# A change to a kernel

A Trainium2 kernel in raw Bass. Each change is traced through the code before it is run; then its result is given, and at the end why.

## The inputs

From the reference program:

~~~python
kernel_name = 'mk_vit_tower_d1_tok_img1024_r4_f052ff'
~~~

The reference program's inputs, by name, type and shape:

~~~text
x: float32 [16, 3, 96, 96]
L0_tok_W: float32 [768, 256]
L0_tok_b: float32 [256]
L0_tok_cls_token: float32 [1, 1, 256]
L0_tok_pos_embedding: float32 [1, 37, 256]
L0_tok_gamma: float32 [256]
L0_tok_beta: float32 [256]
L0_attn_key: float32 [512, 2, 256]
L0_attn_value: float32 [512, 2, 256]
L0_attn_mag_q: float32 []
L0_attn_dir_q: float32 [256, 256]
L0_attn_A_q: float32 [8, 256]
L0_attn_B_q: float32 [256, 8]
L0_attn_bias_q: float32 [256]
L0_attn_mag_v: float32 []
L0_attn_dir_v: float32 [256, 256]
L0_attn_A_v: float32 [8, 256]
L0_attn_B_v: float32 [256, 8]
L0_attn_bias_v: float32 [256]
L0_attn_k_w: float32 [256, 256]
L0_attn_k_b: float32 [256]
L0_attn_out_w: float32 [256, 256]
L0_attn_out_b: float32 [256]
L0_ffn_scale: float32 [256]
L0_ffn_gate_w: float32 [16, 256]
L0_ffn_gate_b: float32 [16]
L0_ffn_mlp1_w: float32 [16, 512, 256]
L0_ffn_mlp1_b: float32 [16, 512]
L0_ffn_mlp2_w: float32 [16, 256, 256]
L0_ffn_mlp2_b: float32 [16, 256]
~~~

## The kernel

This version passes the check below. Parts that the changes do not touch are left out, as marked.

~~~python
import concourse.bass as bass
from concourse import mybir
from contextlib import ExitStack
P = 128
IMGS, CH, SIDE, PATCH = 16, 3, 96, 16
GRID = SIDE // PATCH
POS = GRID * GRID + 1
TOK = POS * IMGS
D_IN = CH * PATCH * PATCH
E = 256
HEADS, HD = 16, 16
RANK = 8
EXPERTS, TOPK, INNER = 16, 4, 256
KC = E // P
KD = D_IN // P
PPT = P // IMGS
HPC = P // HD
TILES = [(t * P, min(P, TOK - t * P)) for t in range((TOK + P - 1) // P)]
NT = len(TILES)
HALF = TOK // 2
ADD_ROWS = POS + 2
EPS = 1e-5
ALPHA, LIMIT = 1.702, 7.0
W1_AT, W2_AT = 0, KC * 2 * INNER
B1_AT = W2_AT + KC * E
PIECES = [0, 352, 704, W2_AT, B1_AT]
W_COLS = B1_AT + 4
UNITS = 4
EARLY = (HALF + P - 1) // P
PADW = P - HD
FRESH, QKV, ATTN, ROUTE, TURN = range(5)
RING = 4
LAG = 4
def build(nc, x_t, w_tok, add_rows, add_sel, proj, dora, rows, cols, mags, gate, gate_b, b2, experts, consts, out):
    fp32, fp32r = mybir.dt.float32, mybir.dt.float32r
    ALU = mybir.AluOpType
    ACT = mybir.ActivationFunctionType
    AX = mybir.AxisListType.X
    r_dram = nc.dram_tensor("route_scratch", [EXPERTS, TOK], fp32, kind="Internal").ap()
    with ExitStack() as ctx:
        def sb(name, shape, dt=fp32):
            return ctx.enter_context(nc.sbuf_tensor(name, shape, dt))
        def sem(name):
            return ctx.enter_context(nc.semaphore(name))
        xt = sb("xt", [P, KD * TOK])
        wt = sb("wt", [P, KD, E])
        addr = sb("addr", [ADD_ROWS, E])
        addsel = sb("addsel", [ADD_ROWS, TOK])
        pw = sb("pw", [P, 4, KC, E])
        dr = sb("dr", [RANK, 4, E])
        rowb = sb("rowb", [P, 4, E])
        colb = sb("colb", [P, 3, KC])
        mag = sb("mag", [P, 2])
        gw = sb("gw", [P, KC, EXPERTS])
        gb = sb("gb", [1, EXPERTS])
        b2s = sb("b2s", [EXPERTS, E])
        cst = sb("cst", [P, 2 * P + HPC])
        ident, ones, mask = cst[:, 0:P], cst[:, P:2 * P], cst[:, 2 * P:2 * P + HPC]
        phalf = sb("phalf", [P, 2])
        wqv = sb("wqv", [P, 2, KC, E])
        ss = sb("ss", [P, 2])
        sst = sb("sst", [P, 2])
        nrm = sb("nrm", [P, 2])
        nrme = sb("nrme", [P, 2])
        nrmi = sb("nrmi", [P, 2])
        dsc = sb("dsc", [P, 2])
# ... lines 67 to 82 left out
        ex = sb("ex", [P, 2, E])
# ... lines 84 to 113 left out
        def ring_of(at, n):
            return ring[:, at * HALF:(at + n) * HALF].rearrange("p (b n) -> p b n", b=n)
        xg, sg, sr, li, sw = (ring_of(i * RING, RING) for i in range(5))
        lc, xs = ring_of(5 * RING, 2), ring_of(5 * RING + 2, 2)
        res = xt[:, 0:KC * TOK].rearrange("p (k n) -> p k n", k=KC)
        bank = [ctx.enter_context(nc.psum_tensor(f"bank{i}", [P, 512], fp32)) for i in range(8)]
        in_w = sem("in_w")
        in_x = [sem(f"in_x{t}") for t in range(NT)]
        in_add, in_dora, in_small, in_gate = sem("in_add"), sem("in_dora"), sem("in_small"), sem("in_gate")
        in_qv, in_ko = sem("in_qv"), sem("in_ko")
# ... lines 124 to 127 left out
        dve_c = sem("dve_chain")
        pool_c = sem("pool_chain")
        set_up = sem("set_up")
        dora_mm, dora_w, dora_sq, dora_sum, dora_tot, dora_nrm, dora_s = (
            sem(n) for n in ("dora_mm", "dora_w", "dora_sq", "dora_sum", "dora_tot", "dora_nrm", "dora_s"))
        emb, hg_done, h1_done, hb_done = sem("emb"), sem("hg_done"), sem("h1_done"), sem("hb_done")
        var = [sem(f"var{i}") for i in range(3)]
# ... lines 135 to 151 left out
        def acc(c, hf):
            return bank[4 + 2 * c + hf][:, 0:HALF]
        def in_flight(step):
            return [step - lag if 0 <= step - lag < NT else None for lag in (FRESH, QKV, ATTN, ROUTE, TURN)]
        def groups(t):
            pn = TILES[t][1] // IMGS
            return [(c, j, min(4, pn - j)) for c in range(KC) for j in range(0, pn, 4)]
        group_at = [sum(len(groups(i)) for i in range(t)) for t in range(NT + 1)]
        O_BANK = bank[2]
        A_BANK = bank[3]
        E_BANK = bank[4]
        T_BANK = bank[5]
        Q_BANK = bank[6]
        P_BANK = bank[7]
# ... lines 166 to 171 left out
        block = ctx.enter_context(nc.Block())
        @block.sync
        def _(sp):
            sp.dma_start(wt[:, :, :], w_tok.rearrange("(k p) n -> p k n", p=P)).then_inc(in_w, 16)
            psrc = proj.rearrange("m (k p) n -> p m k n", p=P)
            for t, (at, n_) in enumerate(TILES):
                sp.dma_start(xt[:, KD * at:KD * (at + n_)], x_t[:, KD * at:KD * (at + n_)]).then_inc(in_x[t], 16)
                if t == 0:
                    for m in range(2):
                        sp.dma_start(pw[:, m], psrc[:, m]).then_inc(in_qv, 16)
                    for m in range(2, 4):
                        sp.dma_start(pw[:, m], psrc[:, m]).then_inc(in_ko, 16)
            def load_expert(e, s):
                sp.dma_start(we[:, s, :], experts[bass.ds(e, 1), :, :].rearrange("a p n -> (a p) n")).then_inc(w_in[s], 16)
            def load_route(e, s, hf):
                cols = slice(hf * HALF, (hf + 1) * HALF)
                sp.dma_start(rb[:, s, cols], r_dram[bass.ds(e, 1), cols].to_broadcast([P, HALF])).then_inc(rb_in[s][hf], 16)
            for s in range(2):
                load_expert(s, s)
            for hf in range(2):
                cols = slice(hf * HALF, (hf + 1) * HALF)
                sp.wait_ge(rt_done, (EARLY, NT)[hf])
                sp.dma_start(r_dram[:, cols], rt[:, cols]).then_inc(r_out, 16)
                sp.wait_ge(r_out, 16 * (hf + 1))
                for s in range(2):
                    load_route(s, s, hf)
            with sp.Fori(1, EXPERTS // 2) as i:
                for s in range(2):
                    sp.wait_ge(w_lo, i * (2 * UNITS) + UNITS * (s - 1))
                    sp.wait_ge(bb_done, i * 2 + s - 1)
                    load_expert(i * 2 + s, s)
                    sp.wait_ge(sr_done, i * (2 * UNITS) + UNITS * (s - 1))
                    for hf in range(2):
                        load_route(i * 2 + s, s, hf)
            for hf in range(2):
                sp.wait_ge(res_dve, hf + 1)
                sp.wait_ge(res_act, hf + 1)
                sp.dma_start(out.rearrange("(k p) n -> p k n", p=P)[:, :, hf * HALF:(hf + 1) * HALF],
                             res[:, :, hf * HALF:(hf + 1) * HALF]).then_inc(y_out, 16)
            sp.wait_ge(y_out, 32)
        @block.gpsimd
        def _(pool):
            n = [0]
            def link(ins):
                n[0] += 1
                ins.then_inc(pool_c, 1)
                pool.wait_ge(pool_c, n[0])
# ... lines 219 to 221 left out
            def inv_root(l, t, w):
                n_ = TILES[t][1]
                pool.wait_ge(var[l], t + 1)
                nc.gpsimd.tensor_tensor(rs[0:n_, l, t, 0:w], ve[0:n_, l, t, 0:w], phalf[0:n_, 0:1].to_broadcast([n_, w]),
                                        ALU.pow).then_inc(rstd[l], 1)
            def sum_base(t):
                n_ = TILES[t][1]
                pool.wait_ge(rstd[2], t + 1)
                link(nc.gpsimd.tensor_scalar(ln[0:n_, t % 2, :], h2[0:n_, t % 2, :], mv[0:n_, 2, t, 0:1], rs[0:n_, 2, t, 0:1],
                                             ALU.subtract, ALU.mult))
                nc.gpsimd.tensor_tensor(hx[0:n_, t, :], h2[0:n_, t % 2, :], ln[0:n_, t % 2, :], ALU.add).then_inc(hx_done, 1)
            def split_tokens(t):
                at, n_ = TILES[t]
                pool.wait_ge(thi_done, t + 1)
                nc.gpsimd.tensor_tensor(tlo[:, :, at:at + n_], tt[:, :, at:at + n_], thi[:, :, at:at + n_],
                                        ALU.subtract).then_inc(tlo_done, 1)
            def add_out_b(t):
                n_ = TILES[t][1]
                pool.wait_ge(h1_done, t + 1)
                nc.gpsimd.tensor_tensor(hb[0:n_, t % 4, :], h1[0:n_, t % 2, :], rowb[0:n_, 3, :], ALU.add).then_inc(hb_done, 1)
            def spread_q(t):
                at, n_ = TILES[t]
                pn, pos = n_ // IMGS, at // IMGS
                pool.wait_ge(q_done, t + 1)
                nc.gpsimd.tensor_tensor(
                    qbd[:, 1, pos:pos + pn, :, :],
                    qt[:, t % 2, 1, 0:n_].rearrange("p (n q) -> p n q", q=IMGS).unsqueeze(2).to_broadcast([P, pn, HPC, IMGS]),
                    mask.unsqueeze(1).unsqueeze(3).to_broadcast([P, pn, HPC, IMGS]), ALU.mult).then_inc(qbd_pool, 1)
            def split_lo(s, j, n):
                pool.wait_ge(w_hi, n)
                a, b = PIECES[j], PIECES[j + 1]
                nc.gpsimd.tensor_tensor(wlo[:, s, a:b], we[:, s, a:b], whi[:, s, a:b], ALU.subtract).then_inc(w_lo, 1)
            for step in range(NT + ATTN):
                fresh, qkv, _, route_t, _ = in_flight(step)
                if route_t is not None:
                    inv_root(2, route_t, 2)
# ... lines 258 to 262 left out
                    spread_q(qkv)
                if fresh is not None:
                    inv_root(1, fresh, 1)
                if step == 0:
                    pool.wait_ge(dora_tot, 1)
                    nc.gpsimd.tensor_tensor(nrm[:, :], sst[:, :], phalf[:, 1:2].to_broadcast([P, 2]),
                                            ALU.pow).then_inc(dora_nrm, 1)
                if fresh is not None:
                    add_out_b(fresh)
                if 2 <= step < 2 + UNITS:
                    split_lo(0, step - 2, step - 1)
            inv_root(2, NT - 1, 2)
            split_tokens(NT - 1)
            sum_base(NT - 1)
            def unit(at, u, split):
                b, s, hf = u % RING, u // UNITS, (u % UNITS) // 2
                if u % 2 == 0:
                    pool.wait_ge(rb_in[s][hf], (at + 1) * 16)
                pool.wait_ge(sg_done, at * (2 * UNITS) + u + 1)
                nc.gpsimd.tensor_tensor(sr[:, b, :], sg[:, b, :], rb[:, s, hf * HALF:(hf + 1) * HALF],
                                        ALU.mult).then_inc(sr_done, 1)
                if split:
                    split_lo(1 - s, u % UNITS, at * (2 * UNITS) + u + UNITS + 1)
# ... lines 286 to 289 left out
                unit(EXPERTS // 2 - 1, u, u < UNITS)
        @block.scalar
        def _(act):
            act.dma_start(dr[:, :, :], dora).then_inc(in_dora, 16)
            for dst, src in ((addr, add_rows), (addsel, add_sel)):
                act.dma_start(dst[:, :], src).then_inc(in_add, 16)
            act.dma_start(rowb[:, :, :], rows.rearrange("(a m) n -> a m n", a=1).to_broadcast([P, 4, E])).then_inc(in_small, 16)
            act.dma_start(cst[:, :], consts).then_inc(in_small, 16)
            act.dma_start(colb[:, :, :], cols).then_inc(in_small, 16)
            act.dma_start(mag[:, :], mags.to_broadcast([P, 2])).then_inc(in_small, 16)
            act.dma_start(gw[:, :, :], gate).then_inc(in_gate, 16)
            act.dma_start(gb[:, :], gate_b).then_inc(in_gate, 16)
            act.dma_start(b2s[:, :], b2).then_inc(in_gate, 16)
            for m in range(2):
                act.wait_ge(dora_w, m + 1)
                if m:
                    act.wait_ge(dora_sq, 1)
                nc.scalar.activation(ex[:, :, :].rearrange("p k n -> p (k n)"), wqv[:, m, :, :].rearrange("p k n -> p (k n)"), ACT.Square,
                                     accum_out=ss[:, m:m + 1]).then_inc(dora_sq, 1)
            act.wait_ge(in_small, 16 * 4)
            def copy_route(t):
                at, n_ = TILES[t]
                act.wait_ge(rt_mm, t + 1)
                nc.scalar.copy(rt[:, at:at + n_], P_BANK[0:EXPERTS, 0:n_]).then_inc(rt_done, 1)
            def exp_scores(t):
                w = KC * TILES[t][1]
                act.wait_ge(s_sub, group_at[t + 1])
                nc.scalar.activation(ex[:, t % 2, 0:w], sd[:, t % 2, 0:w], ACT.Exp, scale=HD ** -0.5).then_inc(s_exp, 1)
            def scale_tokens(t):
                at, n_ = TILES[t]
                act.wait_ge(tt_mm, t + 1)
                for c in range(KC):
                    ins = nc.scalar.activation(tt[:, c, at:at + n_], T_BANK[:, c * n_:(c + 1) * n_], ACT.Copy,
                                               scale=colb[:, 2, c:c + 1])
                ins.then_inc(tt_done, 1)
                for c in range(KC):
                    ins = nc.scalar.activation(thi[:, c, at:at + n_], T_BANK[:, c * n_:(c + 1) * n_], ACT.Copy,
                                               scale=colb[:, 2, c:c + 1])
                ins.then_inc(thi_done, 1)
            def spread_p(t):
                n_ = TILES[t][1]
                act.wait_ge(pt_mm, t + 1)
                if t:
                    act.wait_ge(o_mm, t)
                for j in range(n_ // IMGS):
                    ins = nc.scalar.activation(ptb[0:n_, 0:HPC, j, :], P_BANK[0:n_, 0:P].rearrange("p (h q) -> p h q", h=HPC),
                                               ACT.Copy, scale=mask[0:n_, j:j + 1])
                ins.then_inc(pt_act, 1)
            def bias_qk(t):
                at, n_ = TILES[t]
                act.wait_ge(dora_s, 1)
# ... lines 341 to 353 left out
            def copy_out(t):
                n_ = TILES[t][1]
                act.wait_ge(o_mm, t + 1)
                nc.scalar.copy(ot[:, t % 2, :, 0:n_], O_BANK[:, 0:KC * P].rearrange("p (k n) -> p k n", k=KC)[:, :, 0:n_]
                               ).then_inc(ot_done, 1)
            def copy_normed(t):
                n_ = TILES[t][1]
                act.wait_ge(x2t_mm, t + 1)
                nc.scalar.copy(x2t[:, t % 2, :, 0:n_], T_BANK[:, 0:KC * n_].rearrange("p (k n) -> p k n", k=KC)
                               ).then_inc(x2t_done, 1)
            def exp_gate(t):
                n_ = TILES[t][1]
                act.wait_ge(g_sub, t + 1)
                nc.scalar.activation(ge[0:n_, t, :], gd[0:n_, t, :], ACT.Exp).then_inc(g_exp, 1)
            def split_hi(s, j):
                a, b = PIECES[j], PIECES[j + 1]
                nc.scalar.copy(whi[:, s, a:b], we[:, s, a:b]).then_inc(w_hi, 1)
# ... lines 371 to 385 left out
            def round_s(at, u):
                act.wait_ge(sw_done, at * (2 * UNITS) + u + 1)
                nc.scalar.copy(shi[:, u % RING, :], sw[:, u % RING, :]).then_inc(hi_done, 1)
            for step in range(NT + ATTN):
                fresh, qkv, attn, route_t, turned = in_flight(step)
                if turned is not None:
                    copy_route(turned)
                if attn is not None:
                    exp_scores(attn)
                if route_t is not None:
                    scale_tokens(route_t)
                if attn is not None:
                    spread_p(attn)
                if qkv is not None:
                    bias_qk(qkv)
                if route_t is not None:
                    exp_gate(route_t)
                if attn is not None:
                    copy_out(attn)
                if fresh is not None:
                    copy_normed(fresh)
                if 2 <= step < 2 + UNITS:
                    if step == 2:
                        act.wait_ge(w_in[0], 16)
                    split_hi(0, step - 2)
            copy_route(NT - 2)
            lin(0, 0)
            scale_tokens(NT - 1)
# ... lines 414 to 437 left out
        def _(dve):
            n = [0]
            def link(ins):
                n[0] += 1
                ins.then_inc(dve_c, 1)
                dve.wait_ge(dve_c, n[0])
# ... lines 444 to 464 left out
            def embed_stats(t):
                n_ = TILES[t][1]
                dve.wait_ge(emb, t + 1)
                stats(0, t, E_BANK[0:n_, 0:E]).then_inc(var[0], 1)
                nc.vector.scalar_tensor_tensor(out=hg[0:n_, t % 2, :], in0=E_BANK[0:n_, 0:E], scalar=mv[0:n_, 0, t, 0:1],
                                               in1=rowb[0:n_, 0, :], op0=ALU.subtract, op1=ALU.mult).then_inc(hg_done, 1)
            def embed_norm(t):
                n_ = TILES[t][1]
                dve.wait_ge(hg_done, t + 1)
                dve.wait_ge(rstd[0], t + 1)
                nc.vector.scalar_tensor_tensor(out=h1[0:n_, t % 2, :], in0=hg[0:n_, t % 2, :], scalar=rs[0:n_, 0, t, 0:1],
                                               in1=rowb[0:n_, 1, :], op0=ALU.mult, op1=ALU.add).then_inc(h1_done, 1)
                dve.wait_ge(h1_done, t + 1)
                stats(1, t, h1[0:n_, t % 2, :]).then_inc(var[1], 1)
            def attn_norm(t):
                n_ = TILES[t][1]
                dve.wait_ge(rstd[1], t + 1)
                nc.vector.tensor_scalar(x2[0:n_, t % 2, :], h1[0:n_, t % 2, :], mv[0:n_, 1, t, 0:1], rs[0:n_, 1, t, 0:1],
                                        ALU.subtract, ALU.mult).then_inc(x2_done, 1)
            def score_group(t, i):
                c, j, nj = groups(t)[i]
                k, pn = group_at[t] + i, TILES[t][1] // IMGS
                g0 = c * pn + j
                sc = bank[k % 2][:, 0:nj * P].rearrange("p (j w) -> p j w", w=P)[:, :, PADW:P]
                dve.wait_ge(s_mm, k + 1)
                link(nc.vector.tensor_reduce(mx[:, t, g0:g0 + nj], sc, AX, ALU.max))
                nc.vector.tensor_tensor(sd[:, t % 2, g0 * IMGS:(g0 + nj) * IMGS].rearrange("p (g k) -> p g k", k=IMGS), sc,
                                        mx[:, t, g0:g0 + nj].unsqueeze(2).to_broadcast([P, nj, IMGS]),
                                        ALU.subtract).then_inc(s_sub, 1)
            def softmax_end(t):
                gn = KC * (TILES[t][1] // IMGS)
                e3 = ex[:, t % 2, 0:gn * IMGS].rearrange("p (g k) -> p g k", k=IMGS)
                dve.wait_ge(s_exp, t + 1)
                link(nc.vector.tensor_reduce(sm[:, t, 0:gn], e3, AX, ALU.add))
                link(nc.vector.reciprocal(smi[:, t, 0:gn], sm[:, t, 0:gn]))
                nc.vector.tensor_tensor(pr[:, t % 2, 0:gn * IMGS].rearrange("p (g k) -> p g k", k=IMGS), e3,
                                        smi[:, t, 0:gn].unsqueeze(2).to_broadcast([P, gn, IMGS]),
                                        ALU.mult).then_inc(p_done, 1)
# ... lines 503 to 522 left out
            def spread_p(t):
                n_ = TILES[t][1]
                pn = n_ // IMGS
                dve.wait_ge(pt_mm, t + 1)
                nc.vector.tensor_tensor(
                    ptb[0:n_, HPC:HEADS, 0:pn, :],
                    A_BANK[0:n_, 0:P].rearrange("p (h q) -> p h q", h=HPC).unsqueeze(2).to_broadcast([n_, HPC, pn, IMGS]),
                    mask[0:n_, 0:pn].unsqueeze(1).unsqueeze(3).to_broadcast([n_, HPC, pn, IMGS]), ALU.mult).then_inc(pt_dve, 1)
# ... lines 531 to 544 left out
            def spread_q(t):
                at, n_ = TILES[t]
                pn, pos = n_ // IMGS, at // IMGS
                dve.wait_ge(q_done, t + 1)
                nc.vector.tensor_tensor(
                    qbd[:, 0, pos:pos + pn, :, :],
                    qt[:, t % 2, 0, 0:n_].rearrange("p (n q) -> p n q", q=IMGS).unsqueeze(2).to_broadcast([P, pn, HPC, IMGS]),
                    mask.unsqueeze(1).unsqueeze(3).to_broadcast([P, pn, HPC, IMGS]), ALU.mult).then_inc(qbd_dve, 1)
            def biases(s):
                nc.vector.tensor_copy(bb[:, s, 0:2], we[:, s, B1_AT:B1_AT + 2])
                nc.vector.tensor_scalar_add(bb[:, s, 2:4], we[:, s, B1_AT + 2:B1_AT + 4], 1.0).then_inc(bb_done, 1)
            def first(at, u, more):
# ... lines 557 to 560 left out
                nc.vector.tensor_scalar(xg[:, b, :], bank[2 * (u % 2)][:, 0:HALF], bb[:, s, j:j + 1], LIMIT,
                                        ALU.add, ALU.min).then_inc(xg_done, 1)
                if more and u % UNITS == 1:
                    next_in(dve, at, s)
                    biases(1 - s)
            def second(at, u):
                b = u % RING
                dve.wait_ge(sr_done, at * (2 * UNITS) + u + 1)
                nc.vector.tensor_scalar(lc[:, b % 2, :], li[:, b, :], LIMIT + 1, LIMIT + 1, ALU.max, ALU.min)
                nc.vector.tensor_tensor(xs[:, b % 2, :], xg[:, b, :], sr[:, b, :], ALU.mult).then_inc(xs_done, 1)
                dve.wait_ge(xs_done, at * (2 * UNITS) + u + 1)
                nc.vector.tensor_tensor(sw[:, b, :], xs[:, b % 2, :], lc[:, b % 2, :], ALU.mult).then_inc(sw_done, 1)
            def third(at, u):
                dve.wait_ge(hi_done, at * (2 * UNITS) + u + 1)
                nc.vector.tensor_tensor(slo[:, u % RING, :], sw[:, u % RING, :], shi[:, u % RING, :],
                                        ALU.subtract).then_inc(lo_done, 1)
            dve.wait_ge(in_small, 16 * 4)
            dve.wait_ge(set_up, 4)
            for step in range(NT + ATTN):
                fresh, qkv, attn, route_t, _ = in_flight(step)
                count = len(groups(attn)) if attn is not None else 0
                if route_t is not None:
                    residual(route_t)
                for i in range(0, min(2, count)):
                    score_group(attn, i)
                if route_t is not None:
                    ffn_norm(route_t)
                for i in range(2, count):
                    score_group(attn, i)
                if attn is not None:
                    softmax_end(attn)
                if fresh is not None:
                    embed_stats(fresh)
                if step == 0:
                    for m in range(2):
                        dve.wait_ge(in_qv, 32)
                        dve.wait_ge(dora_mm, m + 1)
                        nc.vector.tensor_tensor(wqv[:, m, :, :], pw[:, m, :, :],
                                                bank[6 + m][:, 0:KC * E].rearrange("p (k n) -> p k n", k=KC),
                                                ALU.add).then_inc(dora_w, 1)
                if attn is not None:
                    spread_p(attn)
                if fresh is not None:
                    embed_norm(fresh)
                if qkv is not None:
                    spread_q(qkv)
                if fresh is not None:
                    attn_norm(fresh)
                if step == 0:
                    dve.wait_ge(dora_sum, 1)
                    nc.vector.tensor_copy(sst[:, :], bank[3][:, 0:2]).then_inc(dora_tot, 1)
                    dve.wait_ge(dora_nrm, 1)
                    link(nc.vector.tensor_scalar_add(nrme[:, :], nrm[:, :], 1e-8))
                    link(nc.vector.reciprocal(nrmi[:, :], nrme[:, :]))
                    nc.vector.tensor_tensor(dsc[:, :], nrmi[:, :], mag[:, :], ALU.mult).then_inc(dora_s, 1)
                    dve.wait_ge(dora_s, 1)
                if route_t is not None:
                    choose(route_t)
                    weigh(route_t)
# ... lines 620 to 650 left out
        @block.tensor
        def _(pe):
            mm = nc.tensor.matmul
            pe.wait_ge(in_dora, 16)
            for m in range(2):
                for k in range(KC):
                    ins = mm(bank[6 + m][:, k * E:(k + 1) * E], dr[:, 2 * m, k * P:(k + 1) * P], dr[:, 2 * m + 1, :],
                             start=(k == 0), stop=True, skip_group_check=True)
                ins.then_inc(dora_mm, 1)
            pe.wait_ge(in_add, 32)
            pe.wait_ge(in_w, 16)
            def turn(dst, src, n_, done):
                for c in range(KC):
                    ins = nc.tensor.transpose(dst[:, c * n_:(c + 1) * n_], src[:, c * P:(c + 1) * P], ident[0:n_, 0:n_])
                ins.then_inc(done, 1)
            def embed(t):
                at, n_ = TILES[t]
                pe.wait_ge(in_x[t], 16)
                if t:
                    pe.wait_ge(hg_done, t)
                if t >= 2:
                    pe.wait_ge(v_done, t - 1)
                o = E_BANK[0:n_, 0:E]
                mm(o, addsel[:, at:at + n_], addr[:, :], start=True, stop=False)
                for k in range(KD):
                    ins = mm(o, xt[:, KD * at + k * n_:KD * at + (k + 1) * n_], wt[:, k, :], start=False, stop=(k == KD - 1))
                ins.then_inc(emb, 1)
            def turn_attn(t):
                n_ = TILES[t][1]
                pe.wait_ge(x2_done, t + 1)
                if t == 0:
                    pe.wait_ge(in_small, 16 * 4)
                if t:
                    pe.wait_ge(x2t_done, t)
                if t >= ROUTE:
                    pe.wait_ge(thi_done, t - ROUTE + 1)
                turn(T_BANK, x2[0:n_, t % 2, :], n_, x2t_mm)
            def turn_ffn(t):
                n_ = TILES[t][1]
                pe.wait_ge(tn_done, t + 1)
                pe.wait_ge(x2t_done, min(t + ROUTE, NT))
                if t:
                    pe.wait_ge(thi_done, t)
                turn(T_BANK, tn[0:n_, t % 2, :], n_, tt_mm)
            def queries_keys(t):
                pe.wait_ge(x2t_done, t + 1)
                if t:
                    pe.wait_ge(qk_done, t)
                else:
                    pe.wait_ge(dora_w, 2)
                    pe.wait_ge(in_ko, 32)
                for i, w in enumerate((wqv[:, 0], pw[:, 2])):
                    for c in range(KC):
                        o = (i * KC + c) * P
                        for k in range(KC):
                            ins = mm(Q_BANK[:, o:o + P], w[:, k, c * P:(c + 1) * P], x2t[:, t % 2, k, :],
                                     start=(k == 0), stop=(k == KC - 1))
                ins.then_inc(qk_mm, 1)
            def values_mm(t):
                n_ = TILES[t][1]
                pe.wait_ge(hg_done, min(t + 2, NT))
                for k in range(KC):
                    ins = mm(E_BANK[0:n_, 0:E], x2t[:, t % 2, k, 0:n_], wqv[:, 1, k, :], start=(k == 0), stop=(k == KC - 1))
                ins.then_inc(v_mm, 1)
# ... lines 715 to 730 left out
            def turn_p(t):
                n_ = TILES[t][1]
                pe.wait_ge(p_done, t + 1)
                if t:
                    pe.wait_ge(h2_done, t)
                if t >= TURN - ATTN:
                    pe.wait_ge(rt_done, t - (TURN - ATTN) + 1)
                for c, o in enumerate((P_BANK, A_BANK)):
                    ins = nc.tensor.transpose(o[0:n_, 0:P], pr[:, t % 2, c * n_:(c + 1) * n_], ident)
                ins.then_inc(pt_mm, 1)
            def mix(t):
                n_ = TILES[t][1]
                pe.wait_ge(v_done, t + 1)
                if t:
                    pe.wait_ge(ot_done, t)
                for c, spread in enumerate((pt_act, pt_dve)):
                    pe.wait_ge(spread, t + 1)
                    for h in range(HPC):
                        ins = mm(O_BANK[:, c * P:(c + 1) * P], vbd[0:n_, c, h * P:(h + 1) * P],
                                 ptb[0:n_, c * HPC + h, :, :].rearrange("p n q -> p (n q)"),
                                 start=(h == 0), stop=(h == HPC - 1))
                ins.then_inc(o_mm, 1)
            def project(t):
                n_ = TILES[t][1]
                pe.wait_ge(ot_done, t + 1)
                for k in range(KC):
                    ins = mm(A_BANK[0:n_, 0:E], ot[:, t % 2, k, 0:n_], pw[:, 3, k, :], start=(k == 0), stop=(k == KC - 1))
                ins.then_inc(a_mm, 1)
            def gate_mm(t):
                at, n_ = TILES[t]
                pe.wait_ge(tt_done, t + 1)
                pe.wait_ge(pt_act, min(t + ROUTE - ATTN + 1, NT))
                if t:
                    pe.wait_ge(rt_done, t)
                else:
                    pe.wait_ge(in_gate, 48)
                o = P_BANK[0:n_, 0:EXPERTS]
                for k in range(KC):
                    mm(o, tt[:, k, at:at + n_], gw[:, k, :], start=(k == 0), stop=False)
                mm(o, ones[0:1, 0:n_], gb[:, :], start=False, stop=True).then_inc(g_mm, 1)
            def turn_route(t):
                n_ = TILES[t][1]
                pe.wait_ge(r_done, t + 1)
                nc.tensor.transpose(P_BANK[0:EXPERTS, 0:n_], route[0:n_, t, :], ident[0:n_, 0:n_]).then_inc(rt_mm, 1)
            def exact(o, w, x, first, last):
                (w_hi_, w_lo_), (x_hi_, x_lo_) = w, x
# ... lines 777 to 779 left out
            def up(at, u):
# ... lines 781 to 792 left out
                ins.then_inc(up_mm, 1)
            def down(at, u, last=False):
                s, j, hf, b = u // UNITS, u % 2, (u % UNITS) // 2, u % RING
                if u % UNITS == 0:
# ... lines 797 to 809 left out
                    if a < b:
                        mm(acc(c, hf)[:, a - lo:b - lo], hx[0:n_, t, c * P:(c + 1) * P], ident[0:n_, a - at:b - at],
                           start=False, stop=False)
            for step in range(NT + ATTN):
                fresh, qkv, attn, route_t, turned = in_flight(step)
                if attn is not None:
                    scores(attn)
                if turned is not None:
                    turn_route(turned)
                if route_t is not None:
                    turn_ffn(route_t)
                if fresh is not None:
                    embed(fresh)
                if attn is not None:
                    turn_p(attn)
                if qkv is not None:
                    queries_keys(qkv)
                    values_mm(qkv)
                if route_t is not None:
                    gate_mm(route_t)
                if attn is not None:
                    mix(attn)
                if fresh is not None:
                    turn_attn(fresh)
                if step == 0:
                    pe.wait_ge(dora_sq, 2)
                    mm(bank[3][:, 0:2], ones, ss[:, :], start=True, stop=True).then_inc(dora_sum, 1)
                if attn is not None:
                    project(attn)
            turn_route(NT - 2)
            pe.wait_ge(tlo_done, EARLY)
            up(0, 0)
# ... lines 842 to 864 left out
def kernel(**inputs):
# ... lines 866 to 872 left out
    x_t = np.concatenate([np.zeros((D_IN, IMGS), f), x], axis=1)
    add_rows = np.concatenate([a["L0_tok_pos_embedding"][0], a["L0_tok_b"][None], a["L0_tok_cls_token"][0]])
    sel = np.zeros((ADD_ROWS, TOK), f)
# ... lines 876 to 878 left out
    sel[POS + 1, :IMGS] = 1
    def col(v):
        return v.reshape(KC, P).T
    w1 = a["L0_ffn_mlp1_w"].reshape(EXPERTS, INNER, 2, KC, P).transpose(0, 4, 3, 2, 1).reshape(EXPERTS, P, -1)
    w2 = a["L0_ffn_mlp2_w"].reshape(EXPERTS, E, KC, P).transpose(0, 3, 2, 1).reshape(EXPERTS, P, -1)
    b1 = a["L0_ffn_mlp1_b"].reshape(EXPERTS, KC, P, 2).transpose(0, 2, 3, 1).reshape(EXPERTS, P, 4)
    consts = np.zeros((P, 2 * P + HPC), f)
    consts[:, :P] = np.eye(P)
    consts[:, P:2 * P] = 1
    consts[np.arange(P), 2 * P + np.arange(P) // HD] = 1
    arrays = {
        "x_t": np.concatenate([x_t[:, at:at + n].reshape(KD, P, n).transpose(1, 0, 2).reshape(P, KD * n) for at, n in TILES], axis=1), "w_tok": a["L0_tok_W"], "add_rows": add_rows, "add_sel": sel,
        "proj": np.stack([a["L0_attn_dir_q"].T, a["L0_attn_dir_v"].T, a["L0_attn_k_w"].T, a["L0_attn_out_w"].T]),
        "dora": np.stack([a["L0_attn_A_q"], a["L0_attn_B_q"].T, a["L0_attn_A_v"], a["L0_attn_B_v"].T], axis=1),
        "rows": np.stack([a["L0_tok_gamma"], a["L0_tok_beta"], a["L0_attn_bias_v"], a["L0_attn_out_b"]]),
        "cols": np.stack([col(a["L0_attn_bias_q"]), col(a["L0_attn_k_b"]), col(a["L0_ffn_scale"])], axis=1),
        "mags": np.stack([a["L0_attn_mag_q"], a["L0_attn_mag_v"]]).reshape(1, 2),
        "gate": a["L0_ffn_gate_w"].T.reshape(KC, P, EXPERTS).transpose(1, 0, 2),
        "gate_b": a["L0_ffn_gate_b"].reshape(1, EXPERTS), "b2": a["L0_ffn_mlp2_b"],
        "experts": np.concatenate([w1, w2, b1], axis=2), "consts": consts,
    }
    arrays = {k: np.ascontiguousarray(v) for k, v in arrays.items()}
    nc = bacc.Bacc("TRN2", target_bir_lowering=False, num_devices=1)
    args = [nc.dram_tensor(f"in_{k}", v.shape, mb.dt.from_np(v.dtype), kind="ExternalInput").ap()
            for k, v in arrays.items()]
    out = nc.dram_tensor("out", [E, TOK], mb.dt.float32, kind="ExternalOutput").ap()
# ... lines 905 to 908 left out
~~~

## The check

Each version is built for the chip and then run in the instruction-level simulator with its race detector on. The run must end, and the outputs must be finite and agree with the reference within bounds. A version can fail by a data race, a semaphore race, a deadlock, NaN or inf, wrong values, a read of memory that it has not written, or a refusal by the build. The simulator fills memory that was never written with NaN and refuses most reads of bytes that still belong to an earlier tile. The race detector takes semaphore waits and drains, with what follows from them, as order. Queue order serves between TensorE's matmuls and transposes, except in the row-tile case below; on another engine it does not order a compute instruction's write after an earlier compute instruction's read, whatever the distance. It also counts as data races, when nothing orders them, two engines on one PSUM bank and 32-partition quadrant, reads included; two matmuls from different row tiles of one tiling mode into one bank and quadrant; and two Pool instructions in which different Q7 cores both read or both write the same 16 partitions, the cores being counted from each operand's start partition. A wait on an engine's compute instruction covers its earlier compute instructions. Most reads of SBUF or PSUM bytes last written under another tensor's name are refused, padding included.

## Change 1, to the kernel above

~~~diff
--- before.py
+++ after.py
@@ -21,6 +21,12 @@
 ADD_ROWS = POS + 2
 EPS = 1e-5
 ALPHA, LIMIT = 1.702, 7.0
+MASK_AT = 2 * P
+COL_AT = MASK_AT + HPC
+MAG_AT = COL_AT + 3 * KC
+GATE_AT = MAG_AT + 2
+CONST_COLS = GATE_AT + KC * EXPERTS
+WARM = 4
 W1_AT, W2_AT = 0, KC * 2 * INNER
 B1_AT = W2_AT + KC * E
 PIECES = [0, 352, 704, W2_AT, B1_AT]
@@ -31,7 +37,7 @@
 FRESH, QKV, ATTN, ROUTE, TURN = range(5)
 RING = 4
 LAG = 4
-def build(nc, x_t, w_tok, add_rows, add_sel, proj, dora, rows, cols, mags, gate, gate_b, b2, experts, consts, out):
+def build(nc, x_t, w_tok, add_rows, add_sel, proj, dora, rows, gate_b, b2, experts, consts, out):
     fp32, fp32r = mybir.dt.float32, mybir.dt.float32r
     ALU = mybir.AluOpType
     ACT = mybir.ActivationFunctionType
@@ -49,13 +55,13 @@
         pw = sb("pw", [P, 4, KC, E])
         dr = sb("dr", [RANK, 4, E])
         rowb = sb("rowb", [P, 4, E])
-        colb = sb("colb", [P, 3, KC])
-        mag = sb("mag", [P, 2])
-        gw = sb("gw", [P, KC, EXPERTS])
         gb = sb("gb", [1, EXPERTS])
         b2s = sb("b2s", [EXPERTS, E])
-        cst = sb("cst", [P, 2 * P + HPC])
-        ident, ones, mask = cst[:, 0:P], cst[:, P:2 * P], cst[:, 2 * P:2 * P + HPC]
+        cst = sb("cst", [P, CONST_COLS])
+        ident, ones, mask = cst[:, 0:P], cst[:, P:2 * P], cst[:, MASK_AT:COL_AT]
+        colb = cst[:, COL_AT:MAG_AT].rearrange("p (m k) -> p m k", m=3)
+        mag = cst[:, MAG_AT:GATE_AT]
+        gw = cst[:, GATE_AT:CONST_COLS].rearrange("p (k n) -> p k n", k=KC)
         phalf = sb("phalf", [P, 2])
         wqv = sb("wqv", [P, 2, KC, E])
         ss = sb("ss", [P, 2])
@@ -128,6 +134,7 @@
         dve_c = sem("dve_chain")
         pool_c = sem("pool_chain")
         set_up = sem("set_up")
+        zeros = sem("zeros")
         dora_mm, dora_w, dora_sq, dora_sum, dora_tot, dora_nrm, dora_s = (
             sem(n) for n in ("dora_mm", "dora_w", "dora_sq", "dora_sum", "dora_tot", "dora_nrm", "dora_s"))
         emb, hg_done, h1_done, hb_done = sem("emb"), sem("hg_done"), sem("h1_done"), sem("hb_done")
@@ -172,15 +179,23 @@
         block = ctx.enter_context(nc.Block())
         @block.sync
         def _(sp):
-            sp.dma_start(wt[:, :, :], w_tok.rearrange("(k p) n -> p k n", p=P)).then_inc(in_w, 16)
             psrc = proj.rearrange("m (k p) n -> p m k n", p=P)
-            for t, (at, n_) in enumerate(TILES):
-                sp.dma_start(xt[:, KD * at:KD * (at + n_)], x_t[:, KD * at:KD * (at + n_)]).then_inc(in_x[t], 16)
-                if t == 0:
-                    for m in range(2):
-                        sp.dma_start(pw[:, m], psrc[:, m]).then_inc(in_qv, 16)
-                    for m in range(2, 4):
-                        sp.dma_start(pw[:, m], psrc[:, m]).then_inc(in_ko, 16)
+            wsrc = w_tok.rearrange("(k p) n -> p k n", p=P)
+            def load_tile(t, k0, k1):
+                at, n_ = TILES[t]
+                cols = slice(KD * at + k0 * n_, KD * at + k1 * n_)
+                sp.dma_start(xt[:, cols], x_t[:, cols]).then_inc(in_x[t], 16)
+            for half in range(2):
+                k0, k1 = half * KD // 2, (half + 1) * KD // 2
+                sp.dma_start(wt[:, k0:k1, :], wsrc[:, k0:k1, :]).then_inc(in_w, 16)
+                load_tile(0, k0, k1)
+            for m in range(2):
+                sp.dma_start(pw[:, m], psrc[:, m]).then_inc(in_qv, 16)
+            load_tile(1, 0, KD)
+            for m in range(2, 4):
+                sp.dma_start(pw[:, m], psrc[:, m]).then_inc(in_ko, 16)
+            for t in range(2, NT):
+                load_tile(t, 0, KD)
             def load_expert(e, s):
                 sp.dma_start(we[:, s, :], experts[bass.ds(e, 1), :, :].rearrange("a p n -> (a p) n")).then_inc(w_in[s], 16)
             def load_route(e, s, hf):
@@ -251,7 +266,16 @@
                 pool.wait_ge(w_hi, n)
                 a, b = PIECES[j], PIECES[j + 1]
                 nc.gpsimd.tensor_tensor(wlo[:, s, a:b], we[:, s, a:b], whi[:, s, a:b], ALU.subtract).then_inc(w_lo, 1)
-            for step in range(NT + ATTN):
+            inv_root(0, 0, 1)
+            inv_root(1, 0, 1)
+            add_out_b(0)
+            inv_root(0, 1, 1)
+            pool.wait_ge(dora_tot, 1)
+            nc.gpsimd.tensor_tensor(nrm[:, :], sst[:, :], phalf[:, 1:2].to_broadcast([P, 2]), ALU.pow).then_inc(dora_nrm, 1)
+            inv_root(1, 1, 1)
+            spread_q(0)
+            add_out_b(1)
+            for step in range(ATTN, NT + ATTN):
                 fresh, qkv, _, route_t, _ = in_flight(step)
                 if route_t is not None:
                     inv_root(2, route_t, 2)
@@ -263,14 +287,9 @@
                     spread_q(qkv)
                 if fresh is not None:
                     inv_root(1, fresh, 1)
-                if step == 0:
-                    pool.wait_ge(dora_tot, 1)
-                    nc.gpsimd.tensor_tensor(nrm[:, :], sst[:, :], phalf[:, 1:2].to_broadcast([P, 2]),
-                                            ALU.pow).then_inc(dora_nrm, 1)
-                if fresh is not None:
                     add_out_b(fresh)
-                if 2 <= step < 2 + UNITS:
-                    split_lo(0, step - 2, step - 1)
+                if step < ATTN + UNITS:
+                    split_lo(0, step - ATTN, step - ATTN + 1)
             inv_root(2, NT - 1, 2)
             split_tokens(NT - 1)
             sum_base(NT - 1)
@@ -290,14 +309,11 @@
                 unit(EXPERTS // 2 - 1, u, u < UNITS)
         @block.scalar
         def _(act):
-            act.dma_start(dr[:, :, :], dora).then_inc(in_dora, 16)
             for dst, src in ((addr, add_rows), (addsel, add_sel)):
                 act.dma_start(dst[:, :], src).then_inc(in_add, 16)
             act.dma_start(rowb[:, :, :], rows.rearrange("(a m) n -> a m n", a=1).to_broadcast([P, 4, E])).then_inc(in_small, 16)
+            act.dma_start(dr[:, :, :], dora).then_inc(in_dora, 16)
             act.dma_start(cst[:, :], consts).then_inc(in_small, 16)
-            act.dma_start(colb[:, :, :], cols).then_inc(in_small, 16)
-            act.dma_start(mag[:, :], mags.to_broadcast([P, 2])).then_inc(in_small, 16)
-            act.dma_start(gw[:, :, :], gate).then_inc(in_gate, 16)
             act.dma_start(gb[:, :], gate_b).then_inc(in_gate, 16)
             act.dma_start(b2s[:, :], b2).then_inc(in_gate, 16)
             for m in range(2):
@@ -306,7 +322,7 @@
                     act.wait_ge(dora_sq, 1)
                 nc.scalar.activation(ex[:, :, :].rearrange("p k n -> p (k n)"), wqv[:, m, :, :].rearrange("p k n -> p (k n)"), ACT.Square,
                                      accum_out=ss[:, m:m + 1]).then_inc(dora_sq, 1)
-            act.wait_ge(in_small, 16 * 4)
+            act.wait_ge(in_small, 16 * 2)
             def copy_route(t):
                 at, n_ = TILES[t]
                 act.wait_ge(rt_mm, t + 1)
@@ -386,28 +402,28 @@
             def round_s(at, u):
                 act.wait_ge(sw_done, at * (2 * UNITS) + u + 1)
                 nc.scalar.copy(shi[:, u % RING, :], sw[:, u % RING, :]).then_inc(hi_done, 1)
-            for step in range(NT + ATTN):
+            copy_normed(0)
+            bias_qk(0)
+            copy_normed(1)
+            for step in range(ATTN, NT + ATTN):
                 fresh, qkv, attn, route_t, turned = in_flight(step)
                 if turned is not None:
                     copy_route(turned)
-                if attn is not None:
-                    exp_scores(attn)
+                exp_scores(attn)
                 if route_t is not None:
                     scale_tokens(route_t)
-                if attn is not None:
-                    spread_p(attn)
+                spread_p(attn)
                 if qkv is not None:
                     bias_qk(qkv)
                 if route_t is not None:
                     exp_gate(route_t)
-                if attn is not None:
-                    copy_out(attn)
+                copy_out(attn)
                 if fresh is not None:
                     copy_normed(fresh)
-                if 2 <= step < 2 + UNITS:
-                    if step == 2:
+                if step < ATTN + UNITS:
+                    if step == ATTN:
                         act.wait_ge(w_in[0], 16)
-                    split_hi(0, step - 2)
+                    split_hi(0, step - ATTN)
             copy_route(NT - 2)
             lin(0, 0)
             scale_tokens(NT - 1)
@@ -574,46 +590,49 @@
                 dve.wait_ge(hi_done, at * (2 * UNITS) + u + 1)
                 nc.vector.tensor_tensor(slo[:, u % RING, :], sw[:, u % RING, :], shi[:, u % RING, :],
                                         ALU.subtract).then_inc(lo_done, 1)
-            dve.wait_ge(in_small, 16 * 4)
+            nc.vector.memset(ex[:, :, :], 0.0).then_inc(zeros, 1)
+            dve.wait_ge(in_small, 16 * 2)
             dve.wait_ge(set_up, 4)
-            for step in range(NT + ATTN):
+            embed_stats(0)
+            embed_norm(0)
+            for m in range(2):
+                dve.wait_ge(in_qv, 32)
+                dve.wait_ge(dora_mm, m + 1)
+                nc.vector.tensor_tensor(wqv[:, m, :, :], pw[:, m, :, :],
+                                        bank[6 + m][:, 0:KC * E].rearrange("p (k n) -> p k n", k=KC), ALU.add).then_inc(dora_w, 1)
+            attn_norm(0)
+            embed_stats(1)
+            dve.wait_ge(dora_sum, 1)
+            nc.vector.tensor_copy(sst[:, :], A_BANK[:, 0:2]).then_inc(dora_tot, 1)
+            embed_norm(1)
+            dve.wait_ge(dora_nrm, 1)
+            link(nc.vector.tensor_scalar_add(nrme[:, :], nrm[:, :], 1e-8))
+            link(nc.vector.reciprocal(nrmi[:, :], nrme[:, :]))
+            nc.vector.tensor_tensor(dsc[:, :], nrmi[:, :], mag[:, :], ALU.mult).then_inc(dora_s, 1)
+            dve.wait_ge(dora_s, 1)
+            spread_q(0)
+            attn_norm(1)
+            values(0)
+            for step in range(ATTN, NT + ATTN):
                 fresh, qkv, attn, route_t, _ = in_flight(step)
-                count = len(groups(attn)) if attn is not None else 0
                 if route_t is not None:
                     residual(route_t)
-                for i in range(0, min(2, count)):
+                for i in range(2):
                     score_group(attn, i)
                 if route_t is not None:
                     ffn_norm(route_t)
-                for i in range(2, count):
+                for i in range(2, len(groups(attn))):
                     score_group(attn, i)
-                if attn is not None:
-                    softmax_end(attn)
+                softmax_end(attn)
                 if fresh is not None:
                     embed_stats(fresh)
-                if step == 0:
-                    for m in range(2):
-                        dve.wait_ge(in_qv, 32)
-                        dve.wait_ge(dora_mm, m + 1)
-                        nc.vector.tensor_tensor(wqv[:, m, :, :], pw[:, m, :, :],
-                                                bank[6 + m][:, 0:KC * E].rearrange("p (k n) -> p k n", k=KC),
-                                                ALU.add).then_inc(dora_w, 1)
-                if attn is not None:
-                    spread_p(attn)
+                spread_p(attn)
                 if fresh is not None:
                     embed_norm(fresh)
                 if qkv is not None:
                     spread_q(qkv)
                 if fresh is not None:
                     attn_norm(fresh)
-                if step == 0:
-                    dve.wait_ge(dora_sum, 1)
-                    nc.vector.tensor_copy(sst[:, :], bank[3][:, 0:2]).then_inc(dora_tot, 1)
-                    dve.wait_ge(dora_nrm, 1)
-                    link(nc.vector.tensor_scalar_add(nrme[:, :], nrm[:, :], 1e-8))
-                    link(nc.vector.reciprocal(nrmi[:, :], nrme[:, :]))
-                    nc.vector.tensor_tensor(dsc[:, :], nrmi[:, :], mag[:, :], ALU.mult).then_inc(dora_s, 1)
-                    dve.wait_ge(dora_s, 1)
                 if route_t is not None:
                     choose(route_t)
                     weigh(route_t)
@@ -651,35 +670,43 @@
         @block.tensor
         def _(pe):
             mm = nc.tensor.matmul
-            pe.wait_ge(in_dora, 16)
-            for m in range(2):
-                for k in range(KC):
-                    ins = mm(bank[6 + m][:, k * E:(k + 1) * E], dr[:, 2 * m, k * P:(k + 1) * P], dr[:, 2 * m + 1, :],
-                             start=(k == 0), stop=True, skip_group_check=True)
-                ins.then_inc(dora_mm, 1)
-            pe.wait_ge(in_add, 32)
-            pe.wait_ge(in_w, 16)
+            def warm_up():
+                pe.wait_ge(zeros, 1)
+                for _ in range(WARM):
+                    mm(bank[0][:, 0:E], ex[:, 0, 0:P], ex[:, 0, :], start=True, stop=True)
+            def dora_update():
+                pe.wait_ge(in_dora, 16)
+                for m in range(2):
+                    for k in range(KC):
+                        ins = mm(bank[6 + m][:, k * E:(k + 1) * E], dr[:, 2 * m, k * P:(k + 1) * P], dr[:, 2 * m + 1, :],
+                                 start=(k == 0), stop=True, skip_group_check=True)
+                    ins.then_inc(dora_mm, 1)
             def turn(dst, src, n_, done):
                 for c in range(KC):
                     ins = nc.tensor.transpose(dst[:, c * n_:(c + 1) * n_], src[:, c * P:(c + 1) * P], ident[0:n_, 0:n_])
                 ins.then_inc(done, 1)
             def embed(t):
                 at, n_ = TILES[t]
-                pe.wait_ge(in_x[t], 16)
                 if t:
+                    pe.wait_ge(in_x[t], 16)
                     pe.wait_ge(hg_done, t)
                 if t >= 2:
                     pe.wait_ge(v_done, t - 1)
                 o = E_BANK[0:n_, 0:E]
-                mm(o, addsel[:, at:at + n_], addr[:, :], start=True, stop=False)
                 for k in range(KD):
-                    ins = mm(o, xt[:, KD * at + k * n_:KD * at + (k + 1) * n_], wt[:, k, :], start=False, stop=(k == KD - 1))
+                    if t == 0 and k % (KD // 2) == 0:
+                        pe.wait_ge(in_w, 16 * (2 * k // KD + 1))
+                        pe.wait_ge(in_x[0], 16 * (2 * k // KD + 1))
+                    mm(o, xt[:, KD * at + k * n_:KD * at + (k + 1) * n_], wt[:, k, :], start=(k == 0), stop=False)
+                if t == 0:
+                    pe.wait_ge(in_add, 32)
+                ins = mm(o, addsel[:, at:at + n_], addr[:, :], start=False, stop=True)
                 ins.then_inc(emb, 1)
             def turn_attn(t):
                 n_ = TILES[t][1]
                 pe.wait_ge(x2_done, t + 1)
                 if t == 0:
-                    pe.wait_ge(in_small, 16 * 4)
+                    pe.wait_ge(in_small, 16 * 2)
                 if t:
                     pe.wait_ge(x2t_done, t)
                 if t >= ROUTE:
@@ -763,7 +790,7 @@
                 if t:
                     pe.wait_ge(rt_done, t)
                 else:
-                    pe.wait_ge(in_gate, 48)
+                    pe.wait_ge(in_gate, 32)
                 o = P_BANK[0:n_, 0:EXPERTS]
                 for k in range(KC):
                     mm(o, tt[:, k, at:at + n_], gw[:, k, :], start=(k == 0), stop=False)
@@ -810,32 +837,36 @@
                     if a < b:
                         mm(acc(c, hf)[:, a - lo:b - lo], hx[0:n_, t, c * P:(c + 1) * P], ident[0:n_, a - at:b - at],
                            start=False, stop=False)
-            for step in range(NT + ATTN):
+            warm_up()
+            embed(0)
+            dora_update()
+            embed(1)
+            turn_attn(0)
+            pe.wait_ge(dora_sq, 2)
+            mm(A_BANK[:, 0:2], ones, ss[:, :], start=True, stop=True).then_inc(dora_sum, 1)
+            queries_keys(0)
+            values_mm(0)
+            for step in range(ATTN, NT + ATTN):
                 fresh, qkv, attn, route_t, turned = in_flight(step)
-                if attn is not None:
-                    scores(attn)
+                scores(attn)
+                if step == ATTN:
+                    turn_attn(1)
                 if turned is not None:
                     turn_route(turned)
                 if route_t is not None:
                     turn_ffn(route_t)
                 if fresh is not None:
                     embed(fresh)
-                if attn is not None:
-                    turn_p(attn)
+                turn_p(attn)
                 if qkv is not None:
                     queries_keys(qkv)
                     values_mm(qkv)
                 if route_t is not None:
                     gate_mm(route_t)
-                if attn is not None:
-                    mix(attn)
+                mix(attn)
                 if fresh is not None:
                     turn_attn(fresh)
-                if step == 0:
-                    pe.wait_ge(dora_sq, 2)
-                    mm(bank[3][:, 0:2], ones, ss[:, :], start=True, stop=True).then_inc(dora_sum, 1)
-                if attn is not None:
-                    project(attn)
+                project(attn)
             turn_route(NT - 2)
             pe.wait_ge(tlo_done, EARLY)
             up(0, 0)
@@ -882,18 +913,20 @@
     w1 = a["L0_ffn_mlp1_w"].reshape(EXPERTS, INNER, 2, KC, P).transpose(0, 4, 3, 2, 1).reshape(EXPERTS, P, -1)
     w2 = a["L0_ffn_mlp2_w"].reshape(EXPERTS, E, KC, P).transpose(0, 3, 2, 1).reshape(EXPERTS, P, -1)
     b1 = a["L0_ffn_mlp1_b"].reshape(EXPERTS, KC, P, 2).transpose(0, 2, 3, 1).reshape(EXPERTS, P, 4)
-    consts = np.zeros((P, 2 * P + HPC), f)
+    consts = np.zeros((P, CONST_COLS), f)
     consts[:, :P] = np.eye(P)
-    consts[:, P:2 * P] = 1
-    consts[np.arange(P), 2 * P + np.arange(P) // HD] = 1
+    consts[:, P:MASK_AT] = 1
+    consts[np.arange(P), MASK_AT + np.arange(P) // HD] = 1
+    for i, name in enumerate(("L0_attn_bias_q", "L0_attn_k_b", "L0_ffn_scale")):
+        consts[:, COL_AT + i * KC:COL_AT + (i + 1) * KC] = col(a[name])
+    consts[:, MAG_AT:GATE_AT] = np.stack([a["L0_attn_mag_q"], a["L0_attn_mag_v"]]).reshape(1, 2)
+    consts[:, GATE_AT:] = a["L0_ffn_gate_w"].T.reshape(KC, P, EXPERTS).transpose(1, 0, 2).reshape(P, -1)
+    tiles = [x_t[:, at:at + n].reshape(KD, P, n).transpose(1, 0, 2).reshape(P, KD * n) for at, n in TILES]
     arrays = {
-        "x_t": np.concatenate([x_t[:, at:at + n].reshape(KD, P, n).transpose(1, 0, 2).reshape(P, KD * n) for at, n in TILES], axis=1), "w_tok": a["L0_tok_W"], "add_rows": add_rows, "add_sel": sel,
+        "x_t": np.concatenate(tiles, axis=1), "w_tok": a["L0_tok_W"], "add_rows": add_rows, "add_sel": sel,
         "proj": np.stack([a["L0_attn_dir_q"].T, a["L0_attn_dir_v"].T, a["L0_attn_k_w"].T, a["L0_attn_out_w"].T]),
         "dora": np.stack([a["L0_attn_A_q"], a["L0_attn_B_q"].T, a["L0_attn_A_v"], a["L0_attn_B_v"].T], axis=1),
         "rows": np.stack([a["L0_tok_gamma"], a["L0_tok_beta"], a["L0_attn_bias_v"], a["L0_attn_out_b"]]),
-        "cols": np.stack([col(a["L0_attn_bias_q"]), col(a["L0_attn_k_b"]), col(a["L0_ffn_scale"])], axis=1),
-        "mags": np.stack([a["L0_attn_mag_q"], a["L0_attn_mag_v"]]).reshape(1, 2),
-        "gate": a["L0_ffn_gate_w"].T.reshape(KC, P, EXPERTS).transpose(1, 0, 2),
         "gate_b": a["L0_ffn_gate_b"].reshape(1, EXPERTS), "b2": a["L0_ffn_mlp2_b"],
         "experts": np.concatenate([w1, w2, b1], axis=2), "consts": consts,
     }
~~~

### Trace

**Step 1. The diff, hunk by hunk.**
- Constants: column offsets inside `cst`, and `WARM = 4`.
- `build` loses `cols, mags, gate`. `colb`, `mag`, `gw` become views of `cst`.
- New semaphore `zeros`.
- SP: `wt` and tile 0 of `xt` each arrive in two DMAs, both on `in_w` and both on `in_x[0]`. `pw` and the other tiles are reordered.
- Pool: steps 0 and 1 unrolled. The loop starts at `ATTN`.
- ACT: `dr` load moved, three loads gone, `in_small` wait 64 to 32, steps 0 and 1 unrolled.
- DVE: memset of `ex`, then steps 0 and 1 unrolled with `wqv` work earlier.
- PE: `warm_up` on `bank[0]`, `dora_update` after `embed(0)`, `embed` with split waits and the `addsel` product last, `turn_attn(1)` after `scores(0)`, `in_gate` 48 to 32.
- Host: `consts` widened, three arrays removed.

**Step 2. Constants and shapes.** HPC = 8, KC = 2, EXPERTS = 16. MASK_AT = 256, COL_AT = 264, MAG_AT = 270, GATE_AT = 272, CONST_COLS = 304. `colb` has 6 columns as (m=3, k=2), and the host fills `COL_AT + i*2` with `col(v)` of shape [128, 2], in the same order. `gw` has 32 columns as (k, n), and the host reshapes [P, KC, EXPERTS] to [P, 32]. `mag` gets a [1, 2] row broadcast over 128 partitions. The contents agree.

**Step 3. Who loads the views before they are read?** `act.dma_start(cst[:, :], consts)` writes all 304 columns. `in_small` now has two DMAs, `rowb` and `cst`. ACT, DVE and PE wait `16 * 2`, the full total, so both have landed. `gate_mm` reads `gw`; PE already waited `in_small` 32 in `turn_attn(0)`. `in_gate` carries `gb` and `b2s`, total 32, and the wait is 32. These are closed by totals.

**Step 4. Memset and warm-up.** `nc.vector.memset(ex[:, :, :], 0.0).then_inc(zeros, 1)` writes all of `ex`, and PE waits `zeros` 1 before it reads `ex[:, 0, :]`. Does ACT's `Square`, which writes `ex`, race with the warm-up reads? ACT waits `dora_w` 1. DVE raises it after `dora_mm` 1, which PE raises after the four warm-up matmuls. A wait on a PE instruction covers earlier ones, so the chain orders them. It also orders the memset before ACT's write. `bank[0]` output is later overwritten by PE's scores. The output [128, 256] fp32 takes 1 KiB, within a bank. Legal.

**Step 5. DVE and Pool head, possible cycle.** PE: warm-up, `embed(0)`, `dora_update`, `embed(1)` (needs `hg_done` 1), `turn_attn(0)` (needs `x2_done` 1). DVE: `embed_stats(0)` gives `hg_done` 1; `embed_norm(0)` needs `rstd[0]` 1 from Pool's first `inv_root(0, 0, 1)`; then `dora_w` 1 and 2; then `attn_norm(0)` needs `rstd[1]` 1 from Pool's `inv_root(1, 0, 1)`. DVE `embed_stats(1)` needs `emb` 2, which needs only `hg_done` 1. `dora_sum` needs ACT's two squares, which need `dora_w` 1 and 2, already given. Pool's `inv_root(0, 1, 1)` needs `var[0]` 2, from `embed_stats(1)`. Pool then waits `dora_tot`, which DVE raises before `embed_norm(1)`; that one needs `rstd[0]` 2, issued before the `dora_tot` wait. `dora_nrm` follows. No cycle appears.

**Step 6. From `dora_s` on.** ACT: `copy_normed(0)` needs `x2t_mm` 1; `bias_qk(0)` waits `dora_s` 1 and the rest of it is left out. Both `spread_q(0)` need `q_done` 1. DVE `attn_norm(1)` needs `rstd[1]` 2, which Pool issues before its `spread_q(0)`. PE `queries_keys(0)` needs `x2t_done` 1, `dora_w` 2 and `in_ko` 32, the full total. It overwrites `bank[6]` after DVE's reads by `dora_w` 2. `values_mm(0)` waits `hg_done` 2, so `E_BANK` is drained. `turn_attn(1)` after `scores(0)` needs `x2_done` 2 and `x2t_done` 1; DVE issues `attn_norm(1)` before any score group. ACT's `copy_normed(1)` precedes `exp_scores(0)`, which the score groups do not wait for. `values` and `scores` are left out in their bodies, so nothing further is claimed of them.

**Step 7. Loops, middle and last.** TOK = 592, NT = 5, so steps run 2 to 6. At step 4, fresh = 4, qkv = 3, attn = 2, route_t = 1, turned = 0. At step 6, fresh and qkv are None, attn = 4, route_t = 3, turned = 2. Attn is always 0 to 4, so the removed `None` tests were true. `split_hi` and `split_lo` run at steps 2 to 5 with pieces 0 to 3, as before. `A_BANK` columns 0:2 are read by DVE before `p_done` 1, which `turn_p(0)` awaits.

**Step 8. `embed` and its accumulation.** `start=(k == 0)` on the first `xt` product and `stop=True` on the `addsel` product make one group in `E_BANK`, all of width 256. `in_add` 32 is the total of two DMAs. Sums differ only by order.

**Step 9. The split waits of tile 0.** KD = 6, so `KD // 2` = 3. At k = 0, `2 * k // KD + 1` = 1: PE waits `in_w` >= 16 and `in_x[0]` >= 16. At k = 3 it waits 32 on both. Who increments? SP issues, with no wait between: `wt[:, 0:3, :]` (+16 `in_w`), tile 0 columns 0:384 (+16 `in_x[0]`), `wt[:, 3:6, :]` (+16 `in_w`), tile 0 columns 384:768 (+16 `in_x[0]`). All four may be in flight together.

Does `in_w` >= 16 mean the first half landed? The Trainium skill's page on DMA bandwidth and descriptors says a DMA's 16 comes as +1 from each participating engine, and that with two DMAs in flight on one semaphore a wait for the first's 16 can pass on the second's early completions. Sharing the SP queue does not help: that page says completion is not FIFO per issuing engine. So 10 increments of the first and 6 of the second can meet `in_w` >= 16 while parts of `wt[:, 0:3, :]` are outstanding. The same holds for `in_x[0]`. Nothing else orders PE's k = 0..2 reads: `zeros` comes from a DVE memset that waits for no load.

**Step 10. Is a partial wait new?** The other multi-DMA load semaphores are awaited at their totals: `in_qv` 32, `in_ko` 32, `in_add` 32, `in_small` 32, `in_gate` 32. `r_out` is awaited after each DMA before the next issues. The old `in_w` and `in_x[0]` each had one DMA. Only the new waits of 16 can be met by different increments.

**Step 11. Weighing.** The head forms no cycle on the printed lines, and the new `ex` accesses are ordered. The fault is the wait for 16 on `in_w`, then on `in_x[0]`, with two unordered DMAs incrementing each. It lies in the program's structure and is present whatever the timing. The unordered read of `wt` follows from it. The forecast is a semaphore race at the first wait of `embed(0)`.

Verdict before the run: it fails with a semaphore race (chance of passing: 6 in 100).

### Result

The version failed with a semaphore race.

~~~text
SemaphoreRace: PE (I-1458) waits for semaphore $100 in_w >= 16, which can be met by SP (I-52) (incremented it to 16) and also by SP (I-54) (incremented it to 32): on hardware the wait may pass after either.
~~~

## Trying a fix

Step 9 found this fault: I-52 and I-54 are the two unordered halves of `wt`, and either can complete `in_w >= 16`. `in_x[0]` has the same slip. Each half needs its own semaphore, which keeps the early start of `embed(0)`.

~~~diff
--- before.py
+++ after.py
@@ -124,5 +124,5 @@
         res = xt[:, 0:KC * TOK].rearrange("p (k n) -> p k n", k=KC)
         bank = [ctx.enter_context(nc.psum_tensor(f"bank{i}", [P, 512], fp32)) for i in range(8)]
-        in_w = sem("in_w")
+        in_w, in_w_late, in_x_late = sem("in_w"), sem("in_w_late"), sem("in_x_late")
         in_x = [sem(f"in_x{t}") for t in range(NT)]
         in_add, in_dora, in_small, in_gate = sem("in_add"), sem("in_dora"), sem("in_small"), sem("in_gate")
@@ -185,8 +185,8 @@
                 at, n_ = TILES[t]
                 cols = slice(KD * at + k0 * n_, KD * at + k1 * n_)
-                sp.dma_start(xt[:, cols], x_t[:, cols]).then_inc(in_x[t], 16)
+                sp.dma_start(xt[:, cols], x_t[:, cols]).then_inc(in_x_late if k0 else in_x[t], 16)
             for half in range(2):
                 k0, k1 = half * KD // 2, (half + 1) * KD // 2
-                sp.dma_start(wt[:, k0:k1, :], wsrc[:, k0:k1, :]).then_inc(in_w, 16)
+                sp.dma_start(wt[:, k0:k1, :], wsrc[:, k0:k1, :]).then_inc((in_w, in_w_late)[half], 16)
                 load_tile(0, k0, k1)
             for m in range(2):
@@ -696,6 +696,6 @@
                 for k in range(KD):
                     if t == 0 and k % (KD // 2) == 0:
-                        pe.wait_ge(in_w, 16 * (2 * k // KD + 1))
-                        pe.wait_ge(in_x[0], 16 * (2 * k // KD + 1))
+                        pe.wait_ge(in_w_late if k else in_w, 16)
+                        pe.wait_ge(in_x_late if k else in_x[0], 16)
                     mm(o, xt[:, KD * at + k * n_:KD * at + (k + 1) * n_], wt[:, k, :], start=(k == 0), stop=False)
                 if t == 0:
~~~

Each of the four semaphores now receives one DMA, and PE waits for its full 16 at k = 0 or k = 3, so no other increment can meet a wait. Tiles 1 to 4 keep `k0` = 0 and their own `in_x[t]`. Two more semaphores are needed. The main risk is a second fault in the reordered head, where left-out bodies of `scores` and `values` matter; the printed order shows none, so a pass is likely. Chance of passing: 82 in 100.

The patched version passed the check.

The pass confirms that one semaphore per DMA closes the race on `in_w` and leaves no second fault that the check sees; the patched version was not run on a chip. The patch cures both split waits, adds no order beyond the landing of each half, and keeps the early start of `embed(0)`. It costs two semaphores. The `in_x_late` lines were not tested apart from the `in_w_late` ones. No other printed place needs mending.

## Why change 1 failed

The rule that decides the case is on the Trainium skill's DMA page: each DMA's 16 is a sum of increments tied to its SDMA engines, and completion is not FIFO per issuing engine. The earlier kernel was protected because `in_w` and `in_x[0]` had one load each, with 16 as the total.

A chip would be exposed too: the skill page reports stale partitions on trn2 from two in-flight DMAs sharing a semaphore. Stale weights in this kernel were not run.

The trace in hindsight. The forecast of the failure was right; step 9 decided it.

Step 1 is false in "with `wqv` work earlier": on DVE the two `wqv` additions stood before `embed_norm(0)` and now stand after it. Both orders keep them before `attn_norm(0)`, and the verdict does not rest on this.

Step 5 is false in "needs only `hg_done` 1": `embed(1)` also waits `in_x[1]` 16. That load has no wait before it, so no cycle follows.

Step 10 is false in "The other multi-DMA load semaphores are awaited at their totals": `w_in[0]` takes several expert loads, yet ACT waits for 16. There the reload is held behind `w_lo` >= 4, which follows ACT's wait.

Step 6 rests partly on the left-out bodies of `bias_qk`, `values` and `scores`. The pass of the patched version, which keeps the new head, settles the cycle and `ex` doubts for the check only.

To carry over. When one load is split into several DMAs on the same semaphore, check every wait below the new total: unless something orders the later DMA's issue after that wait, or after the increments that the wait counts, either DMA's increments can meet it. A shared queue is no such order.
